# A change to a kernel

A Trainium2 kernel in raw Bass. Each change is traced through the code before it is run; then its result is given, and at the end why.

## The inputs

From the reference program:

~~~python
kernel_name = 'mk_seq_preln_d1_jaxref_r4_92ee07'
_drawn_inputs = setup_inputs
def setup_inputs(seed: int=0):
    np.random.seed(seed)
    _w = jnp.asarray
    def _L0_attn_setup():
        import jax, jax.numpy as jnp
        import numpy as np
        B, L, IN_DIM = (4, 512, 256)
        H, D = (16, 64)
        OUT_DIM = 256
        key = jax.random.key(seed)
        k1, k2, k3 = jax.random.split(key, 3)
        inputs = jax.random.normal(k1, (B, L, IN_DIM), dtype=jnp.float32)
        W_qkv = jax.random.normal(k2, (IN_DIM, 3 * H * D), dtype=jnp.float32) * IN_DIM ** (-0.5)
        W_out = jax.random.normal(k3, (H * D, OUT_DIM), dtype=jnp.float32) * (H * D) ** (-0.5)
        return {'inputs': inputs, 'W_qkv': W_qkv, 'W_out': W_out}
    _L0_attn_in = _L0_attn_setup()
    def _L0_ffn_setup():
        import jax, jax.numpy as jnp
        import numpy as np
        ALPHA = 1.0
        key = jax.random.key(seed)
        ks = jax.random.split(key, 7)
        B, S, IN, OUT = (8, 2048, 256, 256)
        RANK, DDIM, UDIM = (4, 100, 50)
        return {'hidden_states': jax.random.normal(ks[0], (B, S, IN), dtype=jnp.float32), 'W': jax.random.normal(ks[1], (OUT, IN), dtype=jnp.float32) * 0.02, 'b': jax.random.normal(ks[2], (OUT,), dtype=jnp.float32) * 0.02, 'lora_down': jax.random.normal(ks[3], (RANK, DDIM), dtype=jnp.float32) * 0.1, 'lora_up': jax.random.normal(ks[4], (UDIM, RANK), dtype=jnp.float32) * 0.1, 'down_aux': jax.random.normal(ks[5], (DDIM, IN), dtype=jnp.float32) * 0.03, 'up_aux': jax.random.normal(ks[6], (OUT, UDIM), dtype=jnp.float32) * 0.03}
    _L0_ffn_in = _L0_ffn_setup()
    _d = {'L0_attn_inputs': _L0_attn_in['inputs'], 'L0_attn_W_qkv': _L0_attn_in['W_qkv'], 'L0_attn_W_out': _L0_attn_in['W_out'], 'L0_ffn_W': _L0_ffn_in['W'], 'L0_ffn_b': _L0_ffn_in['b'], 'L0_ffn_lora_down': _L0_ffn_in['lora_down'], 'L0_ffn_lora_up': _L0_ffn_in['lora_up'], 'L0_ffn_down_aux': _L0_ffn_in['down_aux'], 'L0_ffn_up_aux': _L0_ffn_in['up_aux']}
    _x0 = _d['L0_attn_inputs']
    _d['L0_attn_inputs'] = jax.random.normal(jax.random.fold_in(jax.random.key(seed), 1), (2, 2048, 256), dtype=_x0.dtype)
    del _x0
    return _d
def setup_inputs(seed=0):
    import zlib
    import numpy as np
    out = dict(_drawn_inputs(seed))
    spreads = {}
    factors = {'L0_ffn_b': 2.939,
     'L0_ffn_lora_down': 3.004,
     'L0_ffn_lora_up': 3.341,
     'L0_ffn_down_aux': 3.105,
     'L0_ffn_up_aux': 3.089}
    for name, (base, spread) in spreads.items():
        noise = np.random.default_rng([zlib.crc32(name.encode()), seed]).standard_normal(out[name].shape)
        drawn = base * np.exp(spread * noise) if base else spread * noise
        out[name] = jnp.asarray(drawn.astype(out[name].dtype))
    for name, factor in factors.items():
        out[name] = (out[name] * factor).astype(out[name].dtype)
    return out
~~~

## The kernel

This version passes the check below. Parts that the changes do not touch are left out, as marked.

~~~python
from contextlib import ExitStack
import concourse.bass as bass
from concourse import mybir
P = 128
F32 = mybir.dt.float32
F32R = mybir.dt.float32r
BF16 = mybir.dt.bfloat16
ALU = mybir.AluOpType
ACT = mybir.ActivationFunctionType
AX = mybir.AxisListType
HEADS = 16
TILE = 512
NB = TILE // P
# ... lines 14 to 16 left out
LOADS = 2
PARTS = 4
# ... lines 19 to 70 left out
def project_qkv(nc, x, w_qkv, q_t, k_t, v, consts, lead, L):
# ... lines 72 to 74 left out
    tiles = tokens // TILE
    QK = 2 * hd // P
# ... lines 77 to 82 left out
    assert GROUPS % BANKS == 0 and HALF % STAGES == 0 and tiles % 2 == 0 and BANKS % 2 == 0
    D = P // 2
    KB = L // P
    PIECE = L // LOADS
    PIECE_TILES = PIECE // TILE
# ... lines 88 to 90 left out
    K_GROUP = QK // 2
    LOADED_AT, CAST_AT, CHUNKS_FROM = 14, 6, 11
    chunk_at, diff_at, after = {}, {}, (0, 0)
    for p in range(LOADS):
        T, g = max((PIECE_TILES * (p + 1), CHUNKS_FROM), after)
        for k in range(CH):
            if chunks[k][0] * P // PIECE == p:
                chunk_at[T, g] = k
                T, g = (T, g + 2) if g + 2 < GROUPS else (T + 1, 1)
        after = (T, g)
    TURN_AT = after
    PLACE_AT = (after[0] + 1, 2)
    assert TURN_AT < (tiles - 1, 0) and PIECE_TILES * LOADS < tiles
    ctx = ExitStack()
    with ctx:
        sb = lambda name, shape, dt=F32: ctx.enter_context(nc.sbuf_tensor("a_" + name, shape, dt))
        sem = lambda name: ctx.enter_context(nc.semaphore("a_" + name))
# ... lines 108 to 125 left out
        raw, shift, part_max = lead["raw"], lead["shift"], lead["part_max"]
        neg_max, max_high, max_low = lead["neg_max"], lead["max_high"], lead["max_low"]
        w_loaded = [sem(f"w_loaded{p}") for p in range(W_PARTS)]
        constants = sem("constants")
        w_hi_ready = sem("w_hi_ready")
        w_lo_ready = sem("w_lo_ready")
        x_loaded = [sem(f"x_loaded{u}") for u in range(2)]
        stats_done = sem("stats_done")
        var_ready = sem("var_ready")
        root_ready = sem("root_ready")
        normalised = sem("normalised")
        transposed = sem("transposed")
        xt_hi_ready = sem("xt_hi_ready")
        xt_lo_ready = sem("xt_lo_ready")
        projected = sem("projected")
        emptied = [sem("emptied_a"), sem("emptied_d")]
        stored = lead["stored"]
        def sink(T, g):
            if g < QK:
                dst, row = (q_t, g) if g < QK // 2 else (k_t, g - QK // 2)
                return dst[row * P:(row + 1) * P, bass.ds(T * TILE, TILE)]
            nb, half = divmod(g - QK, VH)
            return v[bass.ds(T * TILE + nb * P, P), half * TILE:(half + 1) * TILE]
        with nc.Block() as block:
            @block.sync
            def _(sp):
                x_t = x.rearrange("(t n p) c -> t p n c", p=P, n=NB)
                sp.dma_start(x_in[0][:], x_t[0]).then_inc(x_loaded[0], 16)
                w_rows = w_qkv.rearrange("(c p) n -> p c n", p=P)
                for p in range(W_PARTS):
                    sp.dma_start(w_raw[:, :, w_cols(p)], w_rows[:, :, w_cols(p)]).then_inc(w_loaded[p], 16)
                    if p == 1:
                        sp.dma_start(x_in[1][:], x_t[1]).then_inc(x_loaded[1], 16)
                def wait_stored(T, g):
                    sp.wait_ge(stored[g % 2][(g // 2) % STAGES], 16 * (T * (HALF // STAGES) + (g // 2) // STAGES + 1) + 1)
                def load_first_piece(p):
                    for T in range(PIECE_TILES * p, PIECE_TILES * (p + 1)):
                        wait_stored(T, 0)
# ... lines 164 to 169 stand in the diff
                            wait_stored(T, g)
                    src = v[0:L, 0:P].rearrange("(j p) c -> p j c", p=P)
                    sp.dma_start(lead["v_in"][:], src).then_inc(lead["v_loaded"], 16)
                def place_first_max():
                    sp.wait_ge(lead["max_rows_ready"], 1)
                    sp.wait_ge(lead["shift_cleared"], 1)
                    for h in range(2):
                        for i, rows in enumerate((max_high, max_low)):
                            sp.dma_start(shift[h * D + i:h * D + i + 1, :].rearrange("o (b i) -> o b i", i=P),
                                         rows[h * KB:(h + 1) * KB, :]).then_inc(lead["max_placed"], 16)
                def tile(T, u, ahead):
                    for g in range(GROUPS):
                        e, s = g % 2, (g // 2) % STAGES
# ... lines 183 to 188 stand in the diff
                            place_first_max()
                        sp.wait_ge(emptied[e], T * HALF + g // 2 + 1 + BANKS // 2)
                        sp.dma_start(sink(T, g), stage[e][s][:]).then_inc(stored[e][s], 16)
                        if ahead and g == 4:
                            sp.wait_ge(normalised, T + 1)
                            rows = x[bass.ds((T + 2) * TILE, TILE), :].rearrange("(n p) c -> p n c", p=P)
                            sp.dma_start(x_in[u][:], rows).then_inc(x_loaded[u], 16)
                for T in range(tiles):
                    tile(T, T % 2, T + 2 < tiles)
                lead["all_stored"] = 16 * (tiles * HALF // STAGES) + 1
            @block.tensor
            def _(pe):
                pe.sem_inc(projected, 2 * GROUPS)
                def transposes(T, u):
                    pe.wait_ge(normalised, T + 1)
                    for c in range(C):
                        for n in range(NB):
                            last = nc.tensor.transpose(turned[:, c, n * P:(n + 1) * P],
                                                       x_norm[u][:, n, c * P:(c + 1) * P], consts["ident"][:])
                    last.then_inc(transposed, 1)
                def group(T, u, g, first=False):
                    if first and g % NB == 0 and g <= QK:
                        pe.wait_ge(w_lo_ready, g // NB + 1 if g < QK else W_PARTS)
                    pe.wait_ge(emptied[g % 2], T * HALF + g // 2 + 1)
                    out = made[:, g % BANKS, :]
                    k = 0
                    for c in range(C):
                        for a, b in (("hi", "hi"), ("lo", "hi"), ("hi", "lo")):
                            w = (w_hi if a == "hi" else w_lo)
                            xt = (xt_hi if b == "hi" else xt_lo)[u]
                            if g < QK:
                                lhs, rhs = w[:, c, g * P:(g + 1) * P], xt[:, c, :]
                            else:
                                nb, half = divmod(g - QK, VH)
                                lhs = xt[:, c, nb * P:(nb + 1) * P]
                                rhs = w[:, c, 2 * hd + half * TILE:2 * hd + (half + 1) * TILE]
# ... lines 225 to 227 left out
                def chunk_products(k):
# ... lines 229 to 232 left out
                    pe.wait_ge(lead["split_hi"], 2 * (ib * P // PIECE + 1))
# ... lines 234 to 260 left out
                for T in range(tiles):
                    tile(T, T % 2, T + 1 < tiles, T == 0)
            def empty(eng, e, T, g):
                s = (g // 2) % STAGES
                eng.wait_ge(projected, T * GROUPS + g + 1 + 2 * GROUPS)
                eng.wait_ge(stored[e][s], (T * (HALF // STAGES) + (g // 2) // STAGES) * 16 + 1)
# ... lines 267 to 269 left out
            def _(act):
                act.sem_inc(emptied[0], BANKS // 2)
                for s in range(STAGES):
                    act.sem_inc(stored[0][s], 1)
# ... lines 274 to 283 left out
                def split_first(p, which):
                    cols = slice(p * PIECE, (p + 1) * PIECE)
                    act.wait_ge(lead["raw_loaded"][p], 32)
                    nc.scalar.copy((q_hi if which else k_hi)[:, cols], raw[:, p, which, :]).then_inc(lead["split_hi"], 1)
                def tile(T, u, ahead, first=False):
                    for g in range(0, GROUPS, 2):
# ... lines 290 to 292 left out
                        for p in range(LOADS):
                            for which in range(2):
                                if (T, g) == (PIECE_TILES * (p + 1), CAST_AT + 2 * which):
# ... lines 296 to 305 left out
                for T in range(tiles):
                    tile(T, T % 2, T + 1 < tiles, T == 0)
            @block.vector
            def _(dve):
                dve.sem_inc(emptied[1], BANKS // 2)
                for s in range(STAGES):
                    dve.sem_inc(stored[1][s], 1)
# ... lines 313 to 381 left out
                for T in range(tiles):
                    tile(T, T % 2, T + 1 < tiles, T // 2 + 1 if T % 2 == 0 else T // 2 + 2, T == 0)
            @block.gpsimd
            def _(pool):
                make_constants(nc, pool, consts, constants)
                nc.gpsimd.memset(shift[:], 0.0).then_inc(lead["shift_cleared"], 1)
                for p in range(LOADS):
                    for which in range(2):
                        pool.wait_ge(lead["split_hi"], 2 * p + which + 1)
                        for half in range(PIECE_TILES):
                            part = slice(p * PIECE + half * TILE, p * PIECE + (half + 1) * TILE)
                            lo, hi = (q_lo, q_hi) if which else (k_lo, k_hi)
                            nc.gpsimd.tensor_tensor(lo[:, part], raw[:, p, which, half * TILE:(half + 1) * TILE],
                                                    halves(hi[:, part]), ALU.subtract).then_inc(lead["split_lo"], 1)
def plan_chunks(chunks, nb, tiles, first_late):
# ... lines 397 to 404 left out
    for t in range(tiles):
        for s in range(0, nb * (t + 1), 2):
            i, last = s // 2, t == tiles - 1
# ... lines 408 to 421 left out
def attention(nc, q_t, k_t, v, o_t, r_t, w_out, batches, scale, consts, lead, tail):
    hd, tokens = q_t.shape
    L = tokens // batches
    D = hd // HEADS
    assert 2 * D == P and batches == 2
    PAIRS = HEADS // 2
    TI = L // TILE
    KB = L // P
    PIECE = L // LOADS
    units = [(t, j) for t in range(TI) for j in range(NB * (t + 1))]
    U = len(units)
# ... lines 433 to 438 left out
    plan = plan_chunks(chunks, NB, TI, PIECE // P)
    order = [k for at in plan for here in at for k in here]
    turn_of = {k: n for n, k in enumerate(order)}
    LAST_CHUNK_PAIR = max(i for i, at in enumerate(plan) if any(at))
    DIAG = NB * TI
    LAST_ITEM = 2 * PAIRS - 1
    RING = 3
    starts = {NB * t * (t + 1) // 2: t for t in range(TI)}
    def late_tile(n, s, previous):
        t = starts.get(s)
        if t is None or (t == 0 and not previous):
            return []
        return [(n, t - 1)] if t else [(n - 1, TI - 1)]
    def ring_uses(following):
        uses = []
        for s in range(0, U, 2):
            if following:
                uses += [("chunk", k) for here in plan[s // 2] for k in here]
                if s // 2 == LAST_CHUNK_PAIR:
                    uses.append(("turn", 0))
            if s in starts:
                uses.append(("denom", (starts[s] - 1) % TI))
        return uses
    ring_banks, at = {}, 0
    for use in ring_uses(True):
        size = 2 if use[0] == "chunk" else 1
        ring_banks[use] = [(at + i) % RING for i in range(size)]
        at += size
    def ring_order(following):
        last = {}
        for use in ring_uses(True):
            for i, bank in enumerate(ring_banks[use]):
                last[bank] = (use, i, -1)
        before = {}
        for use in ring_uses(following):
            before[use] = [last[bank] for bank in ring_banks[use]]
            for i, bank in enumerate(ring_banks[use]):
                last[bank] = (use, i, 0)
# ... lines 477 to 486 stand in the diff
    freed, pool_done, dve_before, sum_pool_read, sum_ready = {}, {}, {}, {}, {}
    pool_adds = dve_ops = 0
    for n in range(2 * PAIRS):
        for s, (t, j) in enumerate(units):
            if dve_adds(n, s) and j == first_dve(n, t) < NB * t:
                freed[n, s] = ("dve", dve_ops + 1)
            elif dve_adds(n, s):
                dve_before[n, s] = dve_ops
                dve_ops += 1
                freed[n, s] = ("dve", dve_ops)
                full = first_dve(n, t) < NB * t
                if full and j == NB * t + NB - 1:
                    dve_ops += 1
                if t and (j == NB * t + NB - 1 if full else j == NB * t):
                    sum_pool_read[n, t] = dve_ops
                sum_ready[n, t] = dve_ops
            elif j:
                pool_adds += 1
                freed[n, s] = ("pool", pool_adds)
                if j == 1:
                    freed[n, s - 1] = ("pool", pool_adds)
                pool_done[n, t] = pool_adds
    AHEAD = 2
    PR = 8
    LOS = 2 * TI
    assert U % PR == 0 and U % 2 == 0 and LOS == len(LO_SLOTS)
    head = lambda h: slice(h * D, (h + 1) * D)
    late_keys = lambda h, side: consts["late_keys"][head(h), side + 1 - h, :]
    early_queries = lambda h, side: consts["early_queries"][head(h), side + 1 - h, :]
    ctx = ExitStack()
    with ctx:
        sb = lambda name, shape, dt=F32: ctx.enter_context(nc.sbuf_tensor("b_" + name, shape, dt))
        ps = lambda name, shape: ctx.enter_context(nc.psum_tensor("b_" + name, shape, F32))
        sem = lambda name: ctx.enter_context(nc.semaphore("b_" + name))
        tail["dve_ops"] = dve_ops
        split = [lead["split"], sb("split1", [P, 4, L], F32R)]
        k_hi, k_lo, q_hi, q_lo = ([split[u][:, i, :] for u in range(2)] for i in range(4))
        shift = [lead["shift"], sb("shift1", [P, L], BF16)]
        v_in = [lead["v_in"], sb("v_in1", [P, KB, P])]
        raw = [lead["raw"][:, i, :, :] for i in range(LOADS)]
        probs = [sb(f"probs{i}", [P, 2, TILE]) for i in range(PR)]
        sum_pool = sb("sum_pool", [P, 2, TILE])
        o_raw, o_norm, recip, sum_dve = tail["o_raw"], tail["o_norm"], tail["recip"], tail["sum_dve"]
        den_row, den_spread, recip_spread = tail["den_row"], tail["den_spread"], tail["recip_spread"]
        KC = hd // P
# ... lines 532 to 538 stand in the diff
        ring = ps("ring", [P, RING, TILE])
        o_acc = ps("o_acc", [P, TILE])
        raw_loaded = lead["raw_loaded"]
        v_loaded = [lead["v_loaded"], sem("v_loaded1")]
        shift_cleared = lead["shift_cleared"]
        split_hi, split_lo = lead["split_hi"], lead["split_lo"]
        chunk_made, chunk_reduced = lead["chunk_made"], lead["chunk_reduced"]
        neg_max_ready, max_turned, max_rows_ready = lead["neg_max_ready"], lead["max_turned"], lead["max_rows_ready"]
        max_placed = [lead["max_placed"], sem("max_placed1")]
        scores_made = sem("scores_made")
        exp_done = sem("exp_done")
        pv_done = sem("pv_done")
        pool_added = sem("pool_added")
        o_copied, o_ready, o_stored = tail["o_copied"], tail["o_ready"], tail["o_stored"]
        dve_added, denom_made = tail["dve_added"], tail["denom_made"]
        den_copied, den_moved, inverted = tail["den_copied"], tail["den_moved"], tail["inverted"]
        inverse_stored, recip_loaded = tail["inverse_stored"], tail["recip_loaded"]
        wo_loaded = sem("wo_loaded")
        def split_diff(eng, vec, m, u, i):
            part, which = divmod(i, 2)
            p, half = divmod(part, TI // LOADS)
            cols = slice(part * TILE, (part + 1) * TILE)
            inner = slice(half * TILE, (half + 1) * TILE)
            lo, hi = (q_lo, q_hi) if which else (k_lo, k_hi)
            eng.wait_ge(split_hi, m * 2 * LOADS + 2 * p + which + 1)
            vec.tensor_tensor(lo[u][:, cols], raw[p][:, which, inner], halves(hi[u][:, cols]),
                              ALU.subtract).then_inc(split_lo, 1)
        with nc.Block() as block:
            @block.sync
            def _(sp):
                def load_piece(item, p):
                    pair, b = item
                    cols = slice(b * L + p * PIECE, b * L + (p + 1) * PIECE)
                    for i, src in enumerate((k_t, q_t)):
                        sp.dma_start(raw[p][:, i, :], src[bass.ds(pair * P, P), cols]).then_inc(raw_loaded[p], 16)
                def load_v(item):
                    pair, b = item
                    src = v[b * L:(b + 1) * L, bass.ds(pair * P, P)].rearrange("(j p) c -> p j c", p=P)
                    sp.dma_start(v_in[b][:], src).then_inc(v_loaded[b], 16)
                def store_o(n, item, t):
                    pair, b = item
                    wait_apart(sp, o_ready, n * TI + t + 1 + 2, o_stored, 1)
                    cols = slice(b * L + t * TILE, b * L + (t + 1) * TILE)
                    sp.dma_start(o_t[bass.ds(pair * P, P), cols], o_norm[:]).then_inc(o_stored, 16)
                def invert(n, t):
                    wait_apart(sp, den_copied, n * TI + t + 2, o_stored, 1)
# ... lines 585 to 588 left out
                    wait_apart(sp, inverted, n * TI + t + 1, o_stored, 1)
                    sp.dma_start(r_t[t].rearrange("h (p i) -> p h i", i=NB), recip_spread[:]).then_inc(inverse_stored, 16)
                    wait_apart(sp, inverse_stored, (n * TI + t + 1) * 16, o_stored, 1)
# ... lines 592 to 594 left out
                def load_first_o(first, past):
                    sp.wait_ge(split_lo, LOS * (LAST_ITEM + 1))
                    sp.wait_ge(o_stored, 16 * TI * LAST_ITEM + 1)
# ... lines 598 to 602 left out
                    sp.dma_start(tail["o_in"][1][:], o_t[:, TILE:2 * TILE].rearrange("(k p) t -> p k t", p=P)
                                 ).then_inc(tail["o_loaded"][1], 16)
                def place_max(m, u):
                    wait_apart(sp, max_rows_ready, m + 1, shift_cleared, 2)
                    for h in range(2):
                        for i, rows in enumerate((max_high, max_low)):
                            sp.dma_start(shift[u][h * D + i:h * D + i + 1, :].rearrange("o (b i) -> o b i", i=P),
                                         rows[h * KB:(h + 1) * KB, :]).then_inc(max_placed[u], 16)
                def item(pair, u, following, second, previous=True):
                    n = pair * 2 + u
                    nxt = (pair + u, 1 - u)
                    if following:
                        wait_apart(sp, pv_done, n * U + 1 + PR, o_stored, 1)
                        load_v(nxt)
                    if previous:
                        invert(n - 1, TI - 1)
                        store_o(n - 1, (pair - 1 + u, 1 - u), TI - 1)
                    if not following:
                        load_first_o(0, 2)
                    invert(n, 0)
                    store_o(n, (pair, u), 0)
                    for p in range(LOADS):
                        if second:
                            wait_apart(sp, split_lo, (n + 1) * LOS + (p + 1) * (LOS // LOADS), o_stored, 1)
                            load_piece((pair + 1, u), p)
                        if not following:
                            if p == 0:
                                load_first_o(2, PARTS)
                            else:
                                load_second_o()
                        invert(n, p + 1)
                        store_o(n, (pair, u), p + 1)
                    if following:
                        place_max(n + 1, 1 - u)
                sp.sem_inc(o_stored, 1)
# ... lines 638 to 645 stand in the diff
            @block.tensor
            def _(pe):
                def score_unit(n, u, s):
                    t, j = units[s]
                    if s == 0:
                        pe.wait_ge(split_lo, n * LOS + LOS)
                        pe.wait_ge(max_placed[u], (n - u) * 32 + 64)
                    pe.wait_ge(exp_done, n * U + s + 1)
                    off = off_of(t, j)
                    lo = min(off, TILE - 2 * P)
                    queries = slice(t * TILE + lo, (t + 1) * TILE)
                    keys = slice(j * P, (j + 1) * P)
                    diagonal = j >= NB * t
                    for h in range(2):
                        nc.tensor.matmul(scores[s % 2][:, h, lo:TILE], consts["first_rows"][head(h), :],
                                         shift[u][head(h), queries], start=True, stop=False)
                    for term, (a, b) in enumerate(((k_hi, q_hi), (k_hi, q_lo), (k_lo, q_hi))):
                        for h in range(2):
                            last = nc.tensor.matmul(scores[s % 2][:, h, lo:TILE], a[u][head(h), keys],
                                                    b[u][head(h), queries], start=False,
                                                    stop=(term == 2 and not diagonal))
                    if diagonal:
                        for side in range(2):
                            cols = slice(off + side * D, off + (side + 1) * D)
                            for h in range(2):
                                last = nc.tensor.matmul(scores[s % 2][:, h, cols], late_keys(h, side),
                                                        consts["pick"][head(h), :], start=False, stop=(side == 1))
                    last.then_inc(scores_made, 1)
                def ring_free(n, before):
                    for (kind, which), i, back in before:
                        if kind == "chunk":
                            pe.wait_ge(chunk_reduced, (n + 1 + back) * 2 * CH + 2 * turn_of[which] + i + 1)
                        elif kind == "turn":
                            pe.wait_ge(max_rows_ready, n + 2 + back)
                        else:
                            pe.wait_ge(den_copied, (n + back) * TI + which + 2 - (TI if which == TI - 1 else 0))
# ... lines 682 to 697 left out
                def chunk(m, u, k):
                    pe.wait_ge(split_hi, m * 2 * LOADS + 2 * (chunks[k][0] * P // PIECE + 1))
# ... lines 700 to 706 left out
                def pv_unit(n, u, s):
# ... lines 708 to 711 left out
                    if j == 0:
                        pe.wait_ge(o_copied, n * TI + t + 1)
                    pe.wait_ge(exp_done, n * U + s + 1 + 2)
# ... lines 715 to 728 left out
                def item(pair, u, following, previous=True):
                    n = pair * 2 + u
                    for s in range(0, U, 2):
                        places = plan[s // 2] if following else ((), (), ())
                        assert s + AHEAD < U or not any(places)
                        for e in range(2):
                            ahead = s + e + AHEAD
                            if ahead < U:
# ... lines 737 to 739 left out
                            elif following:
                                score_unit(n + 1, 1 - u, ahead - U)
# ... lines 742 to 752 left out
                for n in range(2 * PAIRS):
                    item(n // 2, n % 2, n < LAST_ITEM, n > 0)
            @block.scalar
            def _(act):
                def split_copy(u, p, which, loads):
                    cols = slice(p * PIECE, (p + 1) * PIECE)
                    if which == 0:
                        act.wait_ge(raw_loaded[p], loads)
                        nc.scalar.copy(k_hi[u][:, cols], raw[p][:, 0, :]).then_inc(split_hi, 1)
                    else:
                        nc.scalar.copy(q_hi[u][:, cols], raw[p][:, 1, :]).then_inc(split_hi, 1)
                def exponentials(n, s):
                    t, j = units[s]
                    off = off_of(t, j)
                    act.wait_ge(scores_made, n * U + s + 1)
                    act.wait_ge(pv_done, n * U + s + 1)
                    if (n, s) >= (0, PR):
                        adder, count = freed[(n, s - PR) if s >= PR else (n - 1, s - PR + U)]
                        act.wait_ge(dve_added if adder == "dve" else pool_added, count)
                    nc.scalar.activation(probs[s % PR][:, :, off:], scores[s % 2][:, :, off:], ACT.Exp,
                                         scale=scale).then_inc(exp_done, 1)
                def copy_o(n, t):
                    slot = [s for s, (a, _) in enumerate(units) if a == t][-1]
                    act.wait_ge(pv_done, n * U + slot + 1 + PR)
                    act.wait_ge(o_ready, n * TI + t + 1)
                    nc.scalar.copy(o_raw[t % 2][:], o_acc[:]).then_inc(o_copied, 1)
                def weights_high(i):
                    ks = wo_halves[i]
                    act.wait_ge(wo_loaded, 16)
                    act.wait_ge(scores_made, LAST_ITEM * U)
                    nc.scalar.copy(tail["wo_hi"][:, ks, :], consts["wo_raw"][:, ks, :]).then_inc(tail["w_hi_ready"], 1)
                def first_high(p):
                    act.wait_ge(tail["first_loaded"][p], 16)
                    act.wait_ge(scores_made, LAST_ITEM * U)
                    nc.scalar.copy(tail["o_hi"][:, parts[p], :], tail["o_in"][0][:, parts[p], :]).then_inc(tail["o_hi_ready"], 1)
                def copy_denominators(n, t):
                    act.wait_ge(denom_made, n * TI + t + 1)
                    act.wait_ge(den_moved, (n * TI + t) * 64 + 1)
                    denom = ring[:, ring_banks["denom", t][0], 0:DEN]
                    nc.scalar.copy(den_row[:], denom).then_inc(den_copied, 1)
# ... lines 793 to 798 stand in the diff
                        for late in late_tile(n, s - 1, previous):
                            copy_o(*late)
                        for late in late_tile(n, s - 3, previous):
                            copy_denominators(*late)
                        if following:
                            for p in range(LOADS):
                                for which in range(2):
                                    if HI_SLOTS[p][which] == s:
                                        split_copy(1 - u, p, which, (n + 2) * 32)
                        else:
                            if s in WO_SLOTS:
                                weights_high(WO_SLOTS.index(s))
                            if s in PART_SLOTS:
                                first_high(PART_SLOTS.index(s))
                act.sem_inc(exp_done, 2)
                act.sem_inc(o_copied, 1)
                act.sem_inc(den_copied, 1)
                act.sem_inc(den_moved, 1)
                for n in range(2 * PAIRS):
                    item(n // 2, n % 2, n < LAST_ITEM, n > 0)
                copy_o(LAST_ITEM, TI - 1)
            @block.vector
            def _(dve):
                def reduce_chunk(m, k, rowwise, turn):
                    ib, c = chunks[k]
                    width = min(TILE, (ib + 1) * P - c * TILE)
                    dve.wait_ge(chunk_made, m * CH + turn + 1)
                    for h in range(2):
                        nc.vector.tensor_reduce(part_max[:, h, ib, c:c + 1], rowwise[h][:, 0:width], AX.X,
                                                ALU.max).then_inc(chunk_reduced, 1)
                def finish_max(m):
                    dve.wait_ge(chunk_reduced, (m + 1) * 2 * CH)
                    nc.vector.tensor_reduce(neg_max[:, 0:2 * KB].rearrange("p (h b) -> p h b", h=2), part_max[:],
                                            AX.X, ALU.max, negate=True).then_inc(neg_max_ready, 1)
                def take_rows(m):
                    dve.wait_ge(max_turned, m + 1)
# ... lines 835 to 838 left out
                def add_unit(n, s):
# ... lines 840 to 844 left out
                    dve.wait_ge(exp_done, n * U + s + 1 + 2)
# ... lines 846 to 865 left out
                def weights_low(i):
                    ks = wo_halves[i]
                    dve.wait_ge(tail["w_hi_ready"], i + 1)
                    dve.wait_ge(pv_done, LAST_ITEM * U + PR)
# ... lines 870 to 875 left out
                def reciprocals(n, t):
                    dve.wait_ge(den_moved, (n * TI + t + 1) * 64 + 1)
                    nc.vector.reciprocal(recip_spread[:], den_spread[:]).then_inc(inverted, 1)
                def item(pair, u, following, previous=True):
                    n = pair * 2 + u
                    for s, (t, j) in enumerate(units):
# ... lines 882 to 896 left out
                        if not following and s - 1 in PART_SLOTS:
                            first_low(PART_SLOTS.index(s - 1))
                for n in range(2 * PAIRS):
                    item(n // 2, n % 2, n < LAST_ITEM, n > 0)
            @block.gpsimd
            def _(pool):
                def normalise(n, t):
                    pool.wait_ge(recip_loaded, (n * TI + t + 1) * 32)
                    pool.wait_ge(o_copied, n * TI + t + 2)
                    pool.wait_ge(o_stored, (n * TI + t) * 16 + 1)
                    nc.gpsimd.tensor_tensor(o_norm[:], o_raw[t % 2][:], recip[:], ALU.mult).then_inc(o_ready, 1)
                def item(pair, u, following, previous=True):
                    n = pair * 2 + u
                    for s, (t, j) in enumerate(units):
                        if j and not dve_adds(n, s):
                            pool.wait_ge(exp_done, n * U + s + 1 + 2)
# ... lines 913 to 926 left out
                for n in range(2 * PAIRS):
                    item(n // 2, n % 2, n < LAST_ITEM, n > 0)
def project_and_ffn(nc, x, o_t, r_t, bias, ffn_weights, out, consts, tail):
# ... lines 930 to 936 left out
    tiles = tokens // TILE
    ctx = ExitStack()
    with ctx:
        sb = lambda name, shape, dt=F32: ctx.enter_context(nc.sbuf_tensor("c_" + name, shape, dt))
        sem = lambda name: ctx.enter_context(nc.semaphore("c_" + name))
# ... lines 942 to 993 left out
        stored = [sem(f"stored{u}") for u in range(2)]
        halfway = tiles // 2
        first_loaded = tail["first_loaded"]
        all_pairs = HEADS // 2
        o_tiles = tiles * all_pairs
        last_t = tiles // 2 - 1
        last_denom = y[1][:, 0, 0:DEN]
        with nc.Block() as block:
            @block.sync
            def _(sp):
# ... lines 1004 to 1009 left out
                def store(T, u):
                    wait_apart(sp, out_ready, T + 1 + 2, first_loaded[0], 16)
                    sp.dma_start(out[bass.ds(T * TILE, TILE), :].rearrange("(n p) c -> p n c", p=P), out_sb[u][:]
                                 ).then_inc(stored[u], 16)
                def step(T, u, ahead_o, ahead_x, store_last):
                    if ahead_o:
                        wait_apart(sp, o_lo_ready, T + 1 + PARTS, first_loaded[0], 16)
# ... lines 1017 to 1022 left out
                for u in range(2):
                    sp.sem_inc(stored[u], 1)
# ... lines 1025 to 1041 left out
                wait_apart(sp, o_lo_ready, PARTS, first_loaded[0], 16)
                for dst, src in ((down[:], down_t[:, :]), (aux[:], down_aux[:, :]), (up[:], up_t[:, :]),
                                 (up_aux[:], up_aux_t[:, :]), (w_in[:], w_t.rearrange("(c p) n -> p c n", p=P))):
                    sp.dma_start(dst, src).then_inc(merge_loaded, 16)
# ... lines 1046 to 1053 left out
                for T in range(1, tiles - 3):
                    step(T, T % 2, True, True, True)
                step(tiles - 3, 1, False, True, True)
                step(tiles - 2, 0, False, False, True)
                store(tiles - 2, 0)
                store(tiles - 1, 1)
                for u in range(2):
                    sp.wait_ge(stored[u], 16 * halfway + 1)
            @block.tensor
            def _(pe):
                def out_project(T, u, blocks):
                    if blocks[0] == 0:
                        pe.wait_ge(o_lo_ready, T + PARTS)
                        pe.wait_ge(x1_ready, T + 1)
                    for n in blocks:
                        k = 0
                        for kc in range(KC):
                            for a, b in ((o_hi, wo_hi), (o_lo, wo_hi), (o_hi, wo_lo)):
                                last = nc.tensor.matmul(y[u][:, n, :], a[u][:, kc, n * P:(n + 1) * P], b[:, kc, :],
                                                        start=(k == 0), stop=(k == 3 * KC - 1))
                                k += 1
                    if blocks[-1] == NB - 1:
                        last.then_inc(y_made, 1)
                def transposes(T, u):
                    pe.wait_ge(normalised, T + 1)
                    for c in range(C):
                        for n in range(NB):
                            last = nc.tensor.transpose(turned[:, c, n * P:(n + 1) * P],
                                                       x_norm[u][:, n, c * P:(c + 1) * P], consts["ident"][:])
                    last.then_inc(transposed, 1)
                def feed_forward(T, u):
                    pe.wait_ge(merged, 1)
                    pe.wait_ge(xt_ready, T + 1)
                    pe.wait_ge(out_ready, T + 2)
                    for n in range(NB):
                        for c in range(C):
                            last = nc.tensor.matmul(ffn[:, n, :], xt[u][:, c, n * P:(n + 1) * P],
                                                    w_ffn_t[:, c, :], start=(c == 0), stop=(c == C - 1))
# ... lines 1092 to 1099 stand in the diff
                pe.wait_ge(tail["dve_added"], tail["dve_ops"])
                for c in range(4):
                    h, half = divmod(c, 2)
                    cols = slice(half * DEN, (half + 1) * DEN)
                    last = nc.tensor.matmul(last_denom[c * P // 4:(c + 1) * P // 4, :], consts["ones"][:, 0:P // 4],
                                            tail["sum_dve"][last_t % 2][:, h, cols], start=True, stop=True)
                last.then_inc(tail["denom_made"], 1)
                pe.wait_ge(merge_loaded, 16 * 5)
                nc.tensor.matmul(d_ps, down[:], aux[:], start=True, stop=True).then_inc(d_made, 1)
                pe.wait_ge(d_copied, 1)
                nc.tensor.matmul(t_ps, up[:], d_sb[:], start=True, stop=True).then_inc(t_made, 1)
                pe.wait_ge(t_copied, 1)
                for c in range(C):
                    last = nc.tensor.matmul(l_ps[:, c, :], t_sb[:, c * P:(c + 1) * P], up_aux[:], start=True, stop=True)
                last.then_inc(l_made, 1)
                pe.wait_ge(tail["den_copied"], o_tiles + 1)
                for T in range(1, tiles):
                    step(T, T % 2)
                transposes(tiles - 1, 1)
                feed_forward(tiles - 1, 1)
            @block.scalar
            def _(act):
                def high(T, u, loads):
                    act.wait_ge(o_loaded[u], (loads - (u == 0)) * 16)
                    act.wait_ge(y_made, T + 1)
                    nc.scalar.copy(o_hi[u][:], o_in[u][:]).then_inc(o_hi_ready, 1)
                def take_root(T, u):
                    act.wait_ge(var_ready, T + 1)
                    nc.scalar.activation(root[u][:], var_eps[u][:], ACT.Sqrt).then_inc(root_ready, 1)
                def turn(T, u):
                    act.wait_ge(transposed, T + 1)
                    nc.scalar.copy(xt[u][:], turned[:]).then_inc(xt_ready, 1)
                act.sem_inc(y_made, 2)
                high(1, 1, 1)
                act.wait_ge(tail["denom_made"], o_tiles)
# ... lines 1135 to 1144 left out
                turn(tiles - 2, 0)
                take_root(tiles - 1, 1)
                turn(tiles - 1, 1)
            @block.vector
            def _(dve):
                LINKS = 2 + ROOT_LINKS
                def low(T, u):
                    dve.wait_ge(o_hi_ready, T + PARTS)
# ... lines 1153 to 1176 left out
                def finish(T, u, uses):
                    dve.wait_ge(ffn_made, T + 1)
                    dve.wait_ge(biased, T + 1 + 2)
                    dve.wait_ge(stored[u], uses * 16 + 1)
# ... lines 1181 to 1201 left out
                norm(tiles - 1, 1, halfway)
                finish(tiles - 2, 0, halfway - 1)
                finish(tiles - 1, 1, halfway - 1)
# ... lines 1205 to 1221 left out
def attend(nc, rows, w_qkv, w_out, bias, ffn_weights, out_rows, drams, batches, length, scale, consts):
    q_t, k_t, v, o_t, r_t = drams
    with ExitStack() as ctx:
        sb = lambda name, shape, dt=F32: ctx.enter_context(nc.sbuf_tensor("f_" + name, shape, dt))
        sem = lambda name: ctx.enter_context(nc.semaphore("f_" + name))
        lead = {
# ... lines 1228 to 1230 left out
            "raw": sb("raw", [P, LOADS, 2, length // LOADS]),
# ... lines 1232 to 1235 left out
            "raw_loaded": [sem(f"raw_loaded{i}") for i in range(LOADS)],
            "v_loaded": sem("v_loaded"),
            "stored": [[sem(f"stored_{e}{i}") for i in range(STAGES)] for e in "ad"],
            "max_placed": sem("max_placed"),
        }
        for name in ("prepared", "shift_cleared", "split_hi", "split_lo", "chunk_made", "chunk_reduced", "neg_max_ready",
                     "max_turned", "max_high_ready", "max_rows_ready"):
            lead[name] = sem(name)
        project_qkv(nc, rows, w_qkv, q_t, k_t, v, consts, lead, length)
        with ExitStack() as later:
            sb = lambda name, shape, dt=F32: later.enter_context(nc.sbuf_tensor("g_" + name, shape, dt))
            sem = lambda name: later.enter_context(nc.semaphore("g_" + name))
            hd, cin = w_out.shape
            KC = hd // P
            tail = {
# ... lines 1251 to 1257 left out
                "o_in": [lead["raw"][:].rearrange("p a b (c t) -> p (a b c) t", t=TILE), sb("o_in1", [P, KC, TILE])],
# ... lines 1259 to 1263 left out
                "first_loaded": [sem(f"first_loaded{p}") for p in range(PARTS)],
# ... lines 1265 to 1269 left out
            attention(nc, q_t, k_t, v, o_t, r_t, w_out, batches, scale, consts, lead, tail)
            project_and_ffn(nc, rows, o_t, r_t, bias, ffn_weights, out_rows, consts, tail)
def build(nc, x, w_qkv, w_out, w_t, bias, down_t, up_t, down_aux, up_aux_t, out):
# ... lines 1273 to 1277 left out
    q_t = nc.dram_tensor("q_t", [hd, tokens], F32).ap()
    k_t = nc.dram_tensor("k_t", [hd, tokens], F32).ap()
    v = nc.dram_tensor("v", [tokens, hd], F32).ap()
    o_t = nc.dram_tensor("o_t", [hd, tokens], F32).ap()
    r_t = nc.dram_tensor("r_t", [length // TILE, 2, TILE], F32).ap()
    with ExitStack() as ctx:
# ... lines 1284 to 1293 left out
        attend(nc, rows, w_qkv, w_out, bias, (w_t, down_t, up_t, down_aux, up_aux_t), out_rows,
               (q_t, k_t, v, o_t, r_t), batches, length, float(hd // HEADS) ** -0.5, consts)
# ... lines 1296 to 1322 left out
~~~

## The check

Each version is built for the chip and then run in the instruction-level simulator with its race detector on. The run must end, and the outputs must be finite and agree with the reference within bounds. A version can fail by a data race, a semaphore race, a deadlock, NaN or inf, wrong values, a read of memory that it has not written, or a refusal by the build. The simulator fills memory that was never written with NaN and refuses most reads of bytes that still belong to an earlier tile.

## Change 1, to the kernel above

~~~diff
--- before.py
+++ after.py
@@ -164,6 +164,14 @@
                         wait_stored(T, K_GROUP)
                     for i, src in enumerate((k_t, q_t)):
                         sp.dma_start(raw[:, p, i, :], src[0:P, p * PIECE:(p + 1) * PIECE]).then_inc(lead["raw_loaded"][p], 16)
+                def load_second_piece(p):
+                    for T in range(PIECE_TILES * p, PIECE_TILES * (p + 1)):
+                        wait_stored(L // TILE + T, 0)
+                        wait_stored(L // TILE + T, K_GROUP)
+                    sp.wait_ge(lead["split_lo"], 2 * PIECE_TILES * (p + 1))
+                    for i, src in enumerate((k_t, q_t)):
+                        sp.dma_start(raw[:, p, i, :], src[0:P, L + p * PIECE:L + (p + 1) * PIECE]
+                                     ).then_inc(lead["raw_loaded"][p], 16)
                 def load_first_v():
                     for T in range(L // TILE):
                         for g in range(QK, GROUPS, VH):
@@ -183,6 +191,8 @@
                         for p in range(LOADS):
                             if (T, g) == (PIECE_TILES * (p + 1) - 1, LOADED_AT):
                                 load_first_piece(p)
+                            if (T, g) == (tiles - LOADS + p, LOADED_AT):
+                                load_second_piece(p)
                         if (T, g) == (L // TILE, 2):
                             load_first_v()
                         if (T, g) == PLACE_AT:
@@ -477,10 +487,10 @@
         return before, last
     ring_before = {following: ring_order(following)[0] for following in (True, False)}
     ring_last = ring_order(False)[1]
-    LATE_FULL = 4
+    LATE_FULL = (0, 1, 2, 6)
     def dve_adds(n, s):
         t, j = units[s]
-        return j >= NB * t - (LATE_FULL if n == LAST_ITEM and t == TI - 1 else 1 if t else 0)
+        return j >= NB * t - (LATE_FULL[t] if n == LAST_ITEM else 1 if t else 0)
     def first_dve(n, t):
         return next(j for j in range(NB * (t + 1)) if dve_adds(n, starts_of[t] + j))
     starts_of = {t: s for s, t in starts.items()}
@@ -532,7 +542,7 @@
         parts = [slice(p * KC // PARTS, (p + 1) * KC // PARTS) for p in range(PARTS)]
         wo_halves = [slice(0, KC // 2), slice(KC // 2, KC)]
         WO_SLOTS = (4, 5)
-        PART_SLOTS = [U - 16 + 3 * p for p in range(PARTS)]
+        PART_SLOTS = [12 + 3 * p for p in range(PARTS)]
         part_max, neg_max = lead["part_max"], lead["neg_max"]
         max_high, max_low = lead["max_high"], lead["max_low"]
         scores = [ps(f"scores{i}", [P, 2, TILE]) for i in range(2)]
@@ -638,8 +648,6 @@
                 for of_engine in lead["stored"]:
                     for of_stage in of_engine:
                         sp.wait_ge(of_stage, lead["all_stored"])
-                for p in range(LOADS):
-                    load_piece((0, 1), p)
                 sp.dma_start(consts["wo_raw"][:], w_out.rearrange("(k p) n -> p k n", p=P)).then_inc(wo_loaded, 16)
                 for n in range(2 * PAIRS):
                     item(n // 2, n % 2, n < LAST_ITEM, n + 1 < LAST_ITEM, n > 0)
@@ -793,6 +801,10 @@
                 def item(pair, u, following, previous=True):
                     n = pair * 2 + u
                     for s, (t, j) in enumerate(units):
+                        if (n, s) == (0, 2):
+                            for of_engine in lead["stored"]:
+                                for of_stage in of_engine:
+                                    act.wait_ge(of_stage, lead["all_stored"])
                         exponentials(n, s)
                         if s == 0 and following:
                             act.wait_ge(scores_made, n * U + 1)
@@ -1092,8 +1104,11 @@
                     last.then_inc(ffn_made, 1)
                 def step(T, u):
                     out_project(T, u, [0, 1])
-                    transposes(T - 1, 1 - u)
+                    if T < tiles - 1:
+                        transposes(T - 1, 1 - u)
                     out_project(T, u, [2, 3])
+                    if T == tiles - 1:
+                        transposes(T - 1, 1 - u)
                     feed_forward(T - 1, 1 - u)
                 pe.wait_ge(w_lo_ready, 2)
                 out_project(0, 0, [0, 1, 2, 3])
~~~

### Trace

**1. The hunks, in order.**
- a. `load_second_piece(p)` is new on SP. It touches `raw[:, p, i, :]`, DRAM `k_t` and `q_t` rows 0:128 at columns L + p·PIECE, `raw_loaded[p]`, `stored` and `split_lo`.
- b. SP calls it at `(tiles - LOADS + p, LOADED_AT)`.
- c. `LATE_FULL` becomes a tuple, which changes the Vector/Pool split of the last item's sums.
- d. `PART_SLOTS` moves from [24, 27, 30, 33] to [12, 15, 18, 21].
- e. The two `load_piece((0, 1), p)` calls at the start of attention go.
- f. ACT waits on all `stored` semaphores at item 0, s = 2.
- g. In the last PE `step` (T = 7), `transposes(6, 0)` moves behind `out_project(..., [2, 3])`.

**2. Sizes.** tokens = 4096, tiles = 8, L = 2048, PIECE = 1024, PIECE_TILES = 2. hd = 1024, QK = 16, K_GROUP = 8, GROUPS = 24, HALF = 12. In attention TI = 4, U = 4+8+12+16 = 40, LOS = 8, LAST_ITEM = 15.

**3. Is the DRAM source of the early load written?** The hook fires at (6,14) for p = 0 and at (7,14) for p = 1. For p = 0 it waits on the stores of T = 4, 5, groups 0 and 8. For p = 1 these are T = 6, 7. `sink` sends group 0 to `q_t` rows 0:128 and group 8 to `k_t` rows 0:128, at columns T·512. The columns read are 2048..3071 and then 3072..4095, exactly those tiles. At (7,14) the stores (7,0) and (7,8) have already been issued by the same SP queue, so the wait does not depend on a later SP instruction. Each `stored[e][s]` has one store in flight, because `empty` waits for the previous count before it refills that stage, so 16·k+1 means a full landing. This agrees with the Trainium skill's DMA page, where only the full 16 means that the data landed. Closed.

**4. Is `raw[:, p]` free?** Its readers are ACT's `split_first` copy and Pool's subtractions. Pool waits `split_hi` before it reads and gives 2 halves × 2 operands = 4 `split_lo` increments per p, with p = 0 first. SP waits 2·2·(p+1) = 4, then 8. `split_lo` ≥ 4 therefore covers both readers of piece 0, and 8 covers piece 1. ACT's copies stand at (2,6), (2,8), (4,6) and (4,8), long before (6,14), so there is no cycle. Could ACT's wait of 32 on `raw_loaded[p]` be met by a second-load increment? Those DMAs are issued only after `split_lo`, which follows that very wait. Closed.

**5. Counts after the removal.** Item 0 on ACT calls `split_copy(1, p, which, 64)`. First load 32 plus second load 32 gives 64, as with the removed calls. `load_piece` for item 2 waits `split_lo` 8+4 and 8+8, the subtractions of item 1. Data, columns and counts match the removed `load_piece((0, 1), p)`.

**6. What ordering went with the removed calls?** They stood behind SP's waits for every `stored` semaphore. Through `raw_loaded` = 64 they ordered ACT's writes of `split1`, and all later ACT work, behind the store DMAs that read the project stage buffers. Those buffers are released before attention allocates. Without this, a write into reused stage bytes could meet a DMA that still reads them. The new ACT wait covers both engines' semaphores at `lead["all_stored"]`, a value set while the project block is traced, so the name exists. It stands in front of `exponentials(0, 2)`. Exponentials 0 and 1 precede it; the printed lines gave them no such ordering from a split copy before either, except that a copy in slot 0 would have ordered number 1. `HI_SLOTS` is in lines left out. If its first entry is at least 2, the new wait comes no later than the old one and every write it protected stays protected. If it were 0 or 1, the `k_hi[1]` copy would run before the wait, and only an overlap with a stage buffer would matter. Vector and Pool work that hangs on a `split_hi` or `exp_done` increment made from s = 2 on inherits the wait. SP's own waits remain before its `wo_raw` and `v_in1` loads. Open only at the unseen slot.

**7. The adder split, by hand.** For n = 15, t = 0: j ≥ 0. t = 1: j ≥ 3. t = 2: j ≥ 6. t = 3: j ≥ 6, where it was j ≥ 8. For t = 2 Vector owns j = 6..11: j = 6 has no own operation and is freed by the next one (`dve_ops + 1`), j = 7..11 give five, and the merge gives one. Pool owns j = 0..5 with adds at j = 1..5. The shape "first full unit followed by another full unit" existed at t = 3 in the passing kernel. For t = 3 Vector owns j = 6..15 and gives 9 + 1 operations. `freed`, `pool_done`, `sum_pool_read`, `sum_ready` and `tail["dve_ops"]` all come from the same predicate.

**8. Can the new split block the probs ring?** Exp s+8 waits the reader of s. Unit j = 6 needs the add at j = 7, whose exp is s+1, well before s+8. The next tile's first add into `sum_dve[t % 2]` now falls at s = 19 for t = 2 and at 31 for t = 3. The earlier denominators with those parities are at about s = 4 and 12. The body of `add_unit` is left out, but its old form already handled both a full and a diagonal second unit. No printed line contradicts the tables.

**9. `PART_SLOTS` earlier: can ACT stall for ever?** `first_high(0)` and `(1)` at s = 12 and 15 need `load_first_o(0, 2)`, which follows `store_o(14, 3)`. That needs ACT's denominator copy at s = 3, its o copy at s = 1, Vector's reciprocal and Pool's `normalise(14, 3)`. `copy_o(15, 1)` at s = 13 waits `o_ready` ≥ 62, with an initial 2, so 60 normalises, (14,3) included. The passing kernel therefore already needed that normalise by s = 13, one slot away from the new demand at 12. Parts 2 and 3 (s = 18, 21) need `store_o(15, 0)` to be issued. Its copies are at s = 5 and 7, eleven slots or more earlier. Pool's and Vector's exact slots are left out. A stall needs Pool's normalise behind an add of unit 13 or later, which is narrow.

**10. Is the memory of `o_hi` and `o_in[0]` free earlier?** `o_in[0]` is `raw`, and its loads wait `split_lo` ≥ 128, the end of item 15's subtractions. `first_high` waits `scores_made` ≥ 600, every score of item 14, so it does not lean on its slot. DRAM `o_t[:, 0:512]` belongs to batch 0, whose last item is 14; `o_stored` ≥ 961 covers it. `first_low` is left out. Its s−1 rule gives it the slot after that of `first_high` of the same part, which by itself orders nothing between the two engines.

**11. The last PE step.** `out_project(7, 1, [2, 3])` has no wait of its own, so it cannot block. `y_made` for T = 7 now fires before `transposes(6, 0)`. Vector's `norm(7)` may start earlier and writes parity 1, while the transposes read `x_norm[0]`. The old parity-1 reader, `transposes(5, 1)`, ran in step 6. `normalised` cannot reach 8 too soon in a harmful way: `transposes(6)` needs only 7. ACT runs `turn(6)` before `take_root(7)`, and `turn(6)` needs only `transposed` from PE, which by then waits on nothing from tile 7. `feed_forward(6)` still follows the transposes. Vector reads y[1] after its last matmul, while PE writes `turned`. The Trainium skill's PSUM page makes collisions a matter of bank × quadrant. The allocation of `turned` is left out, but as separate 4 KiB tensors y, `turned` and `ffn` fill the eight banks without sharing. Closed.

**12. Weighing.** No printed line yields a fault. The riskiest new access is the early refill of `raw`, closed by `sp.wait_ge(lead["split_lo"], 2 * PIECE_TILES * (p + 1))` and the `wait_stored` pair. The ordering lost with the removed loads is replaced by the ACT wait. Remaining doubt: the first `HI_SLOTS` entry (a data race if it is under 2 and overlaps) and Pool's normalise slot (a deadlock). The forecast is a pass.

Verdict before the run: it passes the check (chance of passing: 82 in 100).

### Result

The version passed the check. It also gave the right result on a Trainium2 chip.

## Why change 1 passed

A near version failed with a data race:

~~~text
RaceCondition: Single-core race (core 0)
WRITE(b_probs4) without proper synchronization with prior op READ(a_stage_a0) that updates f_stored_a0 to 513, but this WRITE only waited on f_stored_a0 >= 497. The prior op is SDMA packets on HWDGE queue of SP (qSPDynamicHW) engines 0,1,2,3,4,5,6,7,8,9,10,11,12,13,14,15 (#213 on engine 0).
Prior Instruction I-494 :  SP DMACopy wait:S[a_emptied_a]>=96 out=[dt.float32@v_set+3801088:[[1024, 128], [1, 512]]] in=[dt.float32@a_stage_a0_set:[[512, 128], [1, 512]]] queue=qSPDynamicHW mode=Copy oob_is_err=True cce_op=AluOpType.bypass single_packet=False ant_dge_precooked=True  update:S[f_stored_a0]+=16
[cut]
~~~

From that version to this one:

~~~diff
--- before.py
+++ after.py
@@ -802,4 +802,8 @@
                     n = pair * 2 + u
                     for s, (t, j) in enumerate(units):
+                        if (n, s) == (0, 2):
+                            for of_engine in lead["stored"]:
+                                for of_stage in of_engine:
+                                    act.wait_ge(of_stage, lead["all_stored"])
                         exponentials(n, s)
                         if s == 0 and following:
~~~

The easiest place to break was memory that attention reuses from the projection. `b_probs4` lies over `a_stage_a0`, and the last store DMAs still read that stage. The removed `load_piece((0, 1), p)` calls stood on SP behind the waits for `lead["all_stored"]`, so ACT's wait on `raw_loaded[p]` for item 1 carried that order to ACT. With the loads moved into the projection, that wait no longer says anything about the last stores.

The near version lacks only the ACT wait. Its message shows the result: a WRITE of `b_probs4` that had waited for `f_stored_a0` >= 497, while the store reading `a_stage_a0` brings it to 513. `lead["all_stored"]` is 16·(8·12/STAGES) + 1; 513 fits STAGES = 3. The writer is `nc.scalar.activation(probs[s % PR]...)` at s = 4, likely of item 0.

Here `act.wait_ge(of_stage, lead["all_stored"])` at `(n, s) == (0, 2)` precedes every write to `probs2` and later ones on ACT's in-order queue. The deciding rule comes from the message: a write must be synchronized with the earlier reader's completion, here by ACT's wait for the value that this completion gives. The skill's DMA page agrees that only the full count shows that the transfer is done.

The refill of `raw` is held by `sp.wait_ge(lead["split_lo"], 2 * PIECE_TILES * (p + 1))`.

The trace in hindsight. The forecast was right. Step 6 decided it: it found the order lost with the removed loads and the ACT wait that restores it. It named the `split1` copies and "all later ACT work"; the victim in the near run was `b_probs4`.

The slots of step 8 hold on a recount: t = 2 follows t = 0 (ends at s = 3) and t = 3 follows t = 1 (ends at s = 11), which puts the denominators at about s = 4 and 12, and the first adds fall at 12 + 7 = 19 and 24 + 7 = 31.

Steps 6, 8, 9, 10 and 11 leaned on left-out lines. The pass settles, for the simulator, the unseen first `HI_SLOTS` entry and Pool's normalise slot.

To carry over. When DMA loads move ahead of a wait for earlier stores, list every engine that got its order from those loads' semaphore, and check that each has a full-count wait, its own or one inherited from another engine, before it first writes memory laid over the stores' source buffers.
